# A change to a kernel

A Trainium2 kernel in raw Bass. Each change is traced through the code before it is run; then its result is given, and at the end why.

## The inputs

From the reference program:

~~~python
kernel_name = 'mk_cond_resid_d4_seqx_r4_a94a6c'
~~~

The reference program's inputs, by name, type and shape:

~~~text
x: float32 [4, 512, 256]
cond_8: float32 [4, 8]
L0_cond_skill_gate: float32 [8, 256, 1024]
L0_cond_skill_up: float32 [8, 256, 1024]
L0_cond_skill_down: float32 [8, 1024, 256]
L0_cond_shared_gate: float32 [256, 1024]
L0_cond_shared_up: float32 [256, 1024]
L0_cond_shared_down: float32 [1024, 256]
L1_cond_W_up: float32 [8, 512, 256]
L1_cond_b_up: float32 [8, 512]
L1_cond_W_gate: float32 [8, 512, 256]
L1_cond_b_gate: float32 [8, 512]
L1_cond_W_down: float32 [8, 256, 512]
L1_cond_b_down: float32 [8, 256]
L2_cond_weight: float32 [8, 256, 256]
L2_cond_mask: float32 [256, 256]
L2_cond_bias: float32 [256]
L3_cond_W_base: float32 [256, 256]
L3_cond_b_base: float32 [256]
L3_cond_As: float32 [8, 16, 256]
L3_cond_Bs: float32 [8, 256, 16]
~~~

## The kernel

This version passes the check below. Parts that the changes do not touch are left out, as marked.

~~~python
import numpy as np
import concourse.bass as bass
from concourse import mybir
from contextlib import ExitStack
F32 = mybir.dt.float32
F32R = mybir.dt.float32r
I32 = mybir.dt.int32
U32 = mybir.dt.uint32
ALU = mybir.AluOpType
ACT = mybir.ActivationFunctionType
AX = mybir.AxisListType
P = 128
B, S, D = 4, 512, 256
E = 8
I0 = 1024
H1 = 512
R = 16
KD = D // P
NQ = S // P
MLP_CHUNKS = I0 // P
CH = 3 * MLP_CHUNKS
C1 = H1 // P
# ... lines 23 to 25 left out
KIND = 2 * 3
SCALE = 1.0 / 12
# ... lines 28 to 34 stand in the diff
OUT_AT = 8
# ... lines 36 to 45 stand in the diff
    return 0 if first(b) else b * (CH + 2 * C1) - C1
def hiddens_before(b):
    return 0 if first(b) else b * (CH + C1) - C1
def splits_done(b, i):
    return b * (CH - 2) + i + 1
def tails_before(b):
    return b * 3 - 1 + len(PREPS) if not first(b) else len(PREPS)
# ... lines 53 to 65 left out
ORDER = {later: list(SCHED[later][0]) for later in SCHED}
def hidden_of(b, i):
# ... lines 68 to 79 stand in the diff
    return m - 3 if m >= 4 else m // 2 - 1
def raw_slot(p):
# ... lines 82 to 86 left out
def build(nc, t):
    ctx = ExitStack()
    with ctx:
        def sb(name, shape, dt=F32):
            return ctx.enter_context(nc.sbuf_tensor(name, shape, dt))
        def sem(name):
            return ctx.enter_context(nc.semaphore(name))
# ... lines 94 to 99 left out
        x_nat = early[:, :].rearrange("p (b q d) -> p b q d", b=B, q=NQ)
        w2_raw = early[:, :].rearrange("p (g k d) -> p g (k d)", g=E, k=KD)
        x_hi = sb("x_hi", [P, KD, B * S], F32R)
        x_lo = sb("x_lo", [P, KD, B * S], F32R)
        xs = sb("xs", [P, KD, S])
        xs_hi = sb("xs_hi", [P, KD, S], F32R)
        xs_lo = sb("xs_lo", [P, KD, S], F32R)
        hid = sb("hid", [P, 2, S])
        hid_hi = sb("hid_hi", [P, 2, S], F32R)
        hid_lo = sb("hid_lo", [P, 2, S], F32R)
        raw_up1 = sb("raw_up1", [P, C1, D])
        raw_gate1 = sb("raw_gate1", [P, C1, D])
        raw_down1 = sb("raw_down1", [P, KD, H1])
        w1_hi = sb("w1_hi", [P, C1, KIND, P], F32R)
        w1_lo = sb("w1_lo", [P, C1, KIND, P], F32R)
        a2 = sb("a2", [P, KD * D])
        a2_hi = sb("a2_hi", [P, KD * D], F32R)
        a2_lo = sb("a2_lo", [P, KD * D], F32R)
        c3 = sb("c3", [P, KD * D])
        c3_hi = sb("c3_hi", [P, KD * D], F32R)
        c3_lo = sb("c3_lo", [P, KD * D], F32R)
        ca_hi = sb("ca_hi", [P, KD * D], F32R)
        ca_lo = sb("ca_lo", [P, KD * D], F32R)
# ... lines 123 to 141 left out
        bias_all = sb("bias_all", [P, B, D])
        out_sb = sb("out_sb", [P, NQ, D])
        bias_diag = out_sb[0:B, :, :]
        ident = sb("ident", [P, P])
# ... lines 146 to 153 stand in the diff
        expo = sb("expo", [B, E])
        zsum = sb("zsum", [B, 1])
# ... lines 156 to 159 left out
        pick = sb("pick", [B, PICK])
        wsum = sb("wsum", [B, 1])
# ... lines 162 to 177 stand in the diff
        bank_b = [ctx.enter_context(nc.psum_tensor(f"bank_b{n}", [P, S], F32)) for n in range(2)]
        out0 = ctx.enter_context(nc.psum_tensor("out0", [P, KD, S], F32))
# ... lines 180 to 188 stand in the diff
        w1_in = sem("w1_in")
        rows_moved = sem("rows_moved")
        last_stored = sem("last_stored")
        const_pool = sem("const_pool")
# ... lines 193 to 197 left out
        split_hi = sem("split_hi")
        split_lo = sem("split_lo")
        a_ready = sem("a_ready")
        b_ready = sem("b_ready")
        act_ready = sem("act_ready")
        hid_ready = sem("hid_ready")
        hid_hi_ready = sem("hid_hi_ready")
        hid_lo_ready = sem("hid_lo_ready")
        down_done = sem("down_done")
        turn_lo = sem("turn_lo")
        turn_hi = sem("turn_hi")
        tail_ready = sem("tail_ready")
        tail_free = sem("tail_free")
        l3_hi = sem("l3_hi")
        x_hi_ready = sem("x_hi_ready")
        xsum_ready = sem("xsum_ready")
        xs_ready = sem("xs_ready")
        xs_hi_ready = sem("xs_hi_ready")
        xs_lo_ready = sem("xs_lo_ready")
        a2_step = sem("a2_step")
        weights_f = sem("weights_f")
        weights_hi = sem("weights_hi")
        weights_lo = sem("weights_lo")
        bias1_staged = sem("bias1_staged")
# ... lines 222 to 227 stand in the diff
                eng.wait_ge(semaphore, value)
        def batch_cols(b):
            return bass.ds(b * S, S)
        def split_slots(i):
            if i < 2:
                return res_hi[:, i], res_lo[:, i]
            s = (i - 2) % W_SLOTS
            return w_hi[:, s], w_lo[:, s]
        @block.sync
        def _(sp):
# ... lines 238 to 251 left out
            def expert_pieces(b, n):
                e = sp.value_load(chosen[0:1, bass.ds(b * 3 + n, 1)], min_val=0, max_val=E - 1)
                rows = [w[bass.ds(e, 1)].rearrange("a r c -> (a r) c") for w in skill]
                for p in range(4 * (n + 1), 4 * (n + 2)):
                    load_piece(p, splits_done(b, 2 * (p - RAW_SLOTS) + 1), *rows)
# ... lines 257 to 263 stand in the diff
                    sp.dma_start(raw[:, raw_slot(0), n:n + 2, cols],
                                 w.rearrange("(k p) i -> p k i", p=P)[:, :, cols]).then_inc(first_in[c], 16)
# ... lines 266 to 275 left out
            with sp.Fori(1, B) as b:
                for p in range(1, 4):
                    last = max(q for q in range(1, PIECES) if raw_slot(q) == raw_slot(p))
                    load_piece(p, splits_done(b - 1, 2 * last + 1), *shared)
# ... lines 280 to 286 stand in the diff
        @block.gpsimd
        def _(pool):
# ... lines 289 to 306 stand in the diff
                    .then_inc(turn_in, 16)
            pool.dma_start(a3, t["L3_cond_As"].rearrange("e r c -> (e r) c")).then_inc(l3_in, 16)
            row = lambda name: t[name].rearrange("(a n) -> a n", a=1)
            pool.dma_start(bias3_b[:, :], row("L3_cond_b_base").broadcast_to([B, D])).then_inc(rows_moved, 16)
            pool.dma_start(bias2_rows, row("L2_cond_bias").broadcast_to([P, D])).then_inc(l3_in, 16)
            pool.dma_start(bias2[:, :], t["L2_cond_bias"].rearrange("(k p) -> p k", p=P),
                           allow_slow_non_contiguous=True).then_inc(l3_in, 16)
# ... lines 314 to 319 left out
            def load_l1(b):
                e = pool.value_load(chosen[0:1, bass.ds(b * 3 + 2, 1)], min_val=0, max_val=E - 1)
                row = lambda name: t["L1_cond_" + name][bass.ds(e, 1)].rearrange("a r c -> (a r) c")
# ... lines 323 to 328 stand in the diff
                               out_sb[:, :, :]).then_inc(rows_moved, 16)
            pool.wait_ge(chosen_ready, 1)
            pool.wait_ge(tail_free, len(PREPS))
            load_l1(0)
            with pool.Fori(1, B) as b:
# ... lines 334 to 339 stand in the diff
        def _(act):
            def split(b, i):
                p = i // 2
                if i < 2:
                    act.wait_ge(first_in[i], 48)
                else:
                    act.wait_ge(raw_in[raw_slot(p)], 64 * raw_uses(b, p))
                if i >= 2:
                    if i - W_SLOTS >= 2:
                        wait(act, down_done, hiddens_before(b) + hidden_of(b, i - W_SLOTS) + 1)
                    elif not first(b):
                        last = max(c for c in range(CH) if c >= 2 and (c - i) % W_SLOTS == 0)
                        act.wait_ge(down_done, hiddens_before(b) - CH + last + 1)
                nc.scalar.activation(split_slots(i)[0], raw[:, raw_slot(p), :, (i % 2) * P:(i % 2 + 1) * P],
                                     ACT.Copy).then_inc(split_hi, 1)
            def activate(b, n, pair, func, bias=None):
# ... lines 356 to 358 left out
                nc.scalar.activation(hid[:, n % 2], bank_a[pair % 2][:, :], func, **kw).then_inc(act_ready, 1)
            def hidden_hi(b, n):
                act.wait_ge(hid_ready, hiddens_before(b) + n + 1)
                wait(act, down_done, hiddens_before(b) + n - 1)
# ... lines 363 to 370 stand in the diff
                    act.wait_ge(l3_in, 48)
                    nc.scalar.activation(a3_hi[:, :], a3, ACT.Copy).then_inc(l3_hi, 1)
                    act.wait_ge(tail_free, PREPS.index(("turn",)) + 1)
                    nc.scalar.activation(b3_y_hi[:, :], b3_y, ACT.Copy).then_inc(l3_hi, 1)
# ... lines 375 to 380 left out
            def l1_chunks(b, n0, pair0):
                for c in range(C1):
                    if c == 0:
                        act.wait_ge(bias1_staged, b)
                    activate(b, n0 + c, pair0 + c, ACT.Silu, bias1[:, c:c + 1])
                    hidden_hi(b, n0 + c)
# ... lines 387 to 397 stand in the diff
                    act.wait_ge(a_ready, pairs_before(B) + m + 1)
                    act.wait_ge(hid_lo_ready, hiddens_before(B) + last_of_slot(m))
                    nc.scalar.activation(hid[slot], bank_a[m % 2][:, 0:HALF], ACT.Silu,
                                         bias=bias1[:, m % C1:m % C1 + 1]).then_inc(act_ready, 1)
# ... lines 402 to 409 stand in the diff
                    activate(b, n, pair, ACT.Gelu_apprx_tanh)
                    if i + SPLIT_AHEAD < CH:
                        split(b, i + SPLIT_AHEAD)
                    hidden_hi(b, n)
                    if first(b) and i in PREP_AT:
                        prep_hi(PREP_AT[i])
# ... lines 416 to 421 stand in the diff
                            residual_hi(b, 1)
                    if i == C_AT:
# ... lines 424 to 445 stand in the diff
                dve.wait_ge(split_hi, splits_done(b, i))
                hi, lo = split_slots(i)
                nc.vector.tensor_tensor(lo, raw[:, raw_slot(i // 2), :, (i % 2) * P:(i % 2 + 1) * P],
                                        hi.bitcast(F32), ALU.subtract).then_inc(split_lo, 1)
            def hidden(b, n, pair, weight=None, bias=None):
                dve.wait_ge(act_ready, hiddens_before(b) + n + 1)
                dve.wait_ge(b_ready, pairs_before(b) + pair + 1)
                tile, bank = hid[:, n % 2], bank_b[pair % 2][:, :]
                if bias is not None:
                    ins = nc.vector.scalar_tensor_tensor(tile, bank, bias, tile, ALU.add, ALU.mult)
# ... lines 456 to 472 left out
            def l1_chunks(b, n0, pair0):
                for c in range(C1):
                    if c == 0:
                        dve.wait_ge(bias1_staged, b)
# ... lines 477 to 484 stand in the diff
            def a2_steps(b, i):
# ... lines 486 to 491 left out
                elif n < E:
                    ins = nc.vector.scalar_tensor_tensor(a2[:, :], w2_raw[:, n, :], mine[:, 5 + n:6 + n], a2[:, :],
                                                         ALU.mult, ALU.add)
                elif n == E:
                    ins = nc.vector.tensor_tensor(a2[:, :], a2[:, :], mask_nat[:, :], ALU.mult)
                else:
                    for k in range(KD):
                        block_k = a2[:, k * D + k * P:k * D + (k + 1) * P]
                        ins = nc.vector.tensor_tensor(block_k, block_k, ident[:, :], ALU.add)
# ... lines 501 to 503 left out
            def c3_sum(b):
                dve.wait_ge(tail_ready, tails_before(b) + product_of(b, "c"))
# ... lines 506 to 548 stand in the diff
                    dve.wait_ge(b_ready, pairs_before(B) + m + 1)
                    nc.vector.scalar_tensor_tensor(hid[slot], bank_b[m % 2][:, 0:HALF], bias1[:, C1 + c:C1 + c + 1],
                                                   hid[slot], ALU.add, ALU.mult).then_inc(hid_ready, 1)
# ... lines 552 to 575 stand in the diff
                ins.then_inc(prep_step, 1)
                dve.wait_ge(prep_step, steps[0])
            def prep(what):
# ... lines 579 to 581 left out
                if what[0] == "x":
                    for k in range(KD):
                        cols = batch_cols(what[1])
                        dve.wait_ge(x_hi_ready, 2 * what[1] + k + 1)
                        ins = nc.vector.tensor_tensor(x_lo[:, k, cols], tail[:, k, :], x_hi[:, k, cols].bitcast(F32),
                                                      ALU.subtract)
                elif what[0] == "route":
                    sums = tail[:, 0, 0:B * PICK]
                    nc.vector.tensor_copy(chosen[0:1, :].rearrange("p (b n) -> p b n", n=3),
                                          sums[0:1, :].rearrange("p (b n) -> p b n", n=PICK)[:, :, 2:5])\
# ... lines 592 to 603 stand in the diff
                        block_k = base_t[:, k, k * P:(k + 1) * P]
                        nc.vector.tensor_tensor(block_k, block_k, ident[:, :], ALU.add)
# ... lines 606 to 627 left out
            def step(ins):
                route_steps[0] += 1
                ins.then_inc(route_step, 1)
                dve.wait_ge(route_step, route_steps[0])
# ... lines 632 to 636 left out
            def route_shares():
# ... lines 638 to 646 left out
                nc.vector.tensor_copy(pick[:, 2:4], arg_p[:, 0:2])
                nc.vector.tensor_copy(pick[:, 4:5], arg_l[:, 0:1])
# ... lines 649 to 660 stand in the diff
                    if i == MLP_CHUNKS:
# ... lines 662 to 669 left out
                    if with_tail:
                        if i == 0:
# ... lines 672 to 677 stand in the diff
                            x2(b, hidden_of(b, L1_AFTER) + C1)
                        if i == OUT_AT:
# ... lines 680 to 692 stand in the diff
                        x_sum(b)
# ... lines 694 to 708 stand in the diff
            def product(out, w_hi_, w_lo_, v_hi, v_lo, start, stop):
                nc.tensor.matmul(out, w_hi_, v_hi, start=start, stop=False)
                nc.tensor.matmul(out, w_hi_, v_lo, start=False, stop=False)
                return nc.tensor.matmul(out, w_lo_, v_hi, start=False, stop=stop)
            def gate_up(b, pair, weights, v_hi, v_lo):
                hi, lo = weights
# ... lines 715 to 719 left out
            def down(b, n, weights, banks, start, stop):
# ... lines 721 to 726 left out
                for j in range(KD):
                    ins = nc.tensor.matmul(banks[:, j, :], hi[:, 4 + j], hid_lo[:, n % 2], start=False, stop=stop)
                ins.then_inc(down_done, 1)
# ... lines 730 to 736 stand in the diff
                        ins = nc.tensor.transpose(bank_a[pair % 2][:, (2 * n + k) * P:(2 * n + k + 1) * P],
                                                  w[:, c, k * P:(k + 1) * P], ident[:, :])
                ins.then_inc(a_ready, 1)
# ... lines 740 to 743 left out
            def wait_pair_free(b, pair):
                if pair >= 2:
                    what, i = ORDER[not first(b)][pair - 2]
                    if what == "turn":
                        pe.wait_ge(turn_lo, C1 * b + i + 1)
                    else:
# ... lines 750 to 760 stand in the diff
                if i == 0 and not first(b):
                    pe.wait_ge(xs_ready, 4 * (b - 1) + 2)
# ... lines 763 to 768 stand in the diff
                    pe.wait_ge(xs_lo_ready, 4 * (b - 1) + 2)
# ... lines 770 to 793 left out
            def x4_tiles(tiles, bank_of):
                for q in tiles:
                    rows = slice(q * P, (q + 1) * P)
                    for k in range(KD):
# ... lines 798 to 817 stand in the diff
                                          xs_hi[:, k, cols], xs_lo[:, k, cols], k == 0, k == KD - 1)
                        ins.then_inc(done, 1)
                def down_half(m):
                    h, c = m // C1, m % C1
                    cols, slot = slice(h * HALF, (h + 1) * HALF), half_slot(m)
                    pe.wait_ge(hid_lo_ready, hiddens_before(B) + m + 1)
# ... lines 824 to 870 stand in the diff
                                            ident[:, :])
# ... lines 872 to 884 left out
            def batch(b, with_tail):
                for i in range(CH):
# ... lines 887 to 909 left out
                    if i == C_AT:
# ... lines 911 to 926 stand in the diff
          "L1_cond_b_gate", "L1_cond_W_down", "L1_cond_b_down", "L2_cond_weight", "L2_cond_mask", "L2_cond_bias",
# ... lines 928 to 943 left out
~~~

## The check

Each version is built for the chip and then run in the instruction-level simulator with its race detector on. The run must end, and the outputs must be finite and agree with the reference within bounds. A version can fail by a data race, a semaphore race, a deadlock, NaN or inf, wrong values, a read of memory that it has not written, or a refusal by the build. The simulator fills memory that was never written with NaN and refuses most reads of bytes that still belong to an earlier tile.

## Change 1, to the kernel above

~~~diff
--- before.py
+++ after.py
@@ -28,7 +28,7 @@
 LORA_SCALE = 32.0 / R
 PICK = 5 + E
 HALF = S // 2
-PREP_AT = {1: ("route",), 2: ("x", 1), 3: ("x", 2), 4: ("x", 3), 5: ("cols",), 6: ("turn",), 8: ("bias",), 9: ("rows",)}
+PREP_AT = {1: ("route",), 2: ("x", 1), 3: ("x", 2), 4: ("x", 3), 5: ("turn",), 8: ("bias",), 9: ("rows",)}
 PREPS = [("x", 0)] + [PREP_AT[i] for i in sorted(PREP_AT)]
 L1_AFTER = 5
 X2_AT = L1_AFTER + 1
@@ -36,10 +36,12 @@
 C_AT = 11
 A_FROM = 9
 A_SPLIT_AT = A_FROM + E + 2
-CA_AT = A_SPLIT_AT + 1
+CA_AT = CH - 1
+CA_SPLIT_AT = 1
 XSUM_AT = 22
 TURN_AT = 17
 SPLIT_AHEAD = 2
+WARM = (7, 6)
 def first(b):
     return isinstance(b, int) and b == 0
 def pairs_before(b):
@@ -68,12 +70,10 @@
     return SCHED[not first(b)][1]["L0", i]
 def pair_of(b, what, i):
     return SCHED[not first(b)][0][what, i]
-ROUTE_STEPS = 15
+ROUTE_STEPS = 13
 A_STEPS = E + 3
 def product_of(b, what):
     return ("out", "c", "ca").index(what) + 1 - first(b)
-def part_of(m, halves):
-    return (slice(None), slice(None), slice(m * HALF, (m + 1) * HALF)) if halves else (slice(None), m)
 def half_slot(m):
     return slice(None), (m % 4) // 2, slice((m % 2) * HALF, (m % 2 + 1) * HALF)
 def last_of_slot(m):
@@ -146,8 +146,6 @@
         ones = sb("ones", [B, P])
         expand = sb("expand", [E, P])
         logits = sb("logits", [B, E])
-        iota_i = sb("iota_i", [B, E], I32)
-        iota_f = sb("iota_f", [B, E])
         top_l = sb("top_l", [B, 8])
         arg_l = sb("arg_l", [B, 8], U32)
         neg_max = sb("neg_max", [B, 1])
@@ -162,16 +160,13 @@
         wrec = sb("wrec", [B, 1])
         wnorm = sb("wnorm", [B, 2])
         wpart = sb("wpart", [B, 2])
-        warm = hid[:, 0, :]
-        onehot = sb("onehot", [B, E])
+        warm = hid[:, 0, 0:P]
         pick_diag = sb("pick_diag", [B, B, PICK])
         picks = sb("picks", [P, B, PICK])
         chosen = sb("chosen", [1, B * 3], I32)
-        cond_oh_t = sb("cond_oh_t", [E, 2, B])
+        cond_t = sb("cond_t", [E, B])
         y_lora = sb("y_lora", [P, B])
-        bias1_nat = raw_up1[0:E, :, :].rearrange("e c d -> e (c d)")
-        bias1_down = sb("bias1_down", [E, D])
-        bias1_all = sb("bias1_all", [P, B, 2 * C1 + KD])
+        bias1_raw = sb("bias1_raw", [P, 2 * C1 + KD])
         bias1 = sb("bias1", [P, 2 * C1 + KD])
         mine = sb("mine", [P, PICK])
         bank_a = [ctx.enter_context(nc.psum_tensor(f"bank_a{n}", [P, S], F32)) for n in range(2)]
@@ -180,9 +175,9 @@
         tail = ctx.enter_context(nc.psum_tensor("tail", [P, KD, S], F32))
         raw_in = [sem(f"raw_in{s}") for s in range(RAW_SLOTS)]
         first_in = [sem(f"first_in{c}") for c in range(2)]
-        x_in = [sem(f"x_in{b}") for b in range(B)]
+        x0_in = [sem(f"x0_in{k}") for k in range(KD)]
+        x_in = [None] + [sem(f"x_in{b}") for b in range(1, B)]
         cond_in = sem("cond_in")
-        bias1_in = sem("bias1_in")
         w2_in = sem("w2_in")
         turn_in = sem("turn_in")
         l3_in = sem("l3_in")
@@ -222,6 +217,12 @@
         mine_staged = sem("mine_staged")
         out_ready = sem("out_ready")
         warm_ready = sem("warm_ready")
+        x0_turned = sem("x0_turned")
+        bank0_done = sem("bank0_done")
+        end_hi = sem("end_hi")
+        end_f = sem("end_f")
+        end_lo = sem("end_lo")
+        end_rows = sem("end_rows")
         block = ctx.enter_context(nc.Block())
         def wait(eng, semaphore, value):
             if not (isinstance(value, int) and value <= 0):
@@ -257,7 +258,7 @@
             x_rows = t["x"].rearrange("b (p q) d -> b p q d", q=NQ)
             for k in range(KD):
                 cols = slice(k * P, (k + 1) * P)
-                sp.dma_start(x_nat[:, 0, :, cols], x_rows[0][:, :, cols]).then_inc(x_in[0], 16)
+                sp.dma_start(x_nat[:, 0, :, cols], x_rows[0][:, :, cols]).then_inc(x0_in[k], 16)
             for c in range(2):
                 cols = slice(c * P, (c + 1) * P)
                 for n, w in ((0, shared[0]), (2, shared[1])):
@@ -280,7 +281,7 @@
                 expert_pieces(b, 0)
                 expert_pieces(b, 1)
             for h in range(2):
-                sp.wait_ge(out_ready, 2 * (B - 1) + h + 1)
+                sp.wait_ge(out_ready, 2 * (B - 1) + 1 + 2 * h)
                 sp.dma_start(t["out"][B - 1].rearrange("(p q) d -> p q d", q=NQ)[:, 2 * h:2 * h + 2],
                              out_sb[:, 2 * h:2 * h + 2, :]).then_inc(last_stored, 16)
             sp.wait_ge(last_stored, 32)
@@ -289,18 +290,14 @@
             pool.dma_start(logits[:, :], t["cond_8"]).then_inc(cond_in, 16)
             nc.gpsimd.memset(ident[:, :], 0.0).then_inc(const_pool, 1)
             nc.gpsimd.memset(expand[:, :], 1.0).then_inc(const_pool, 1)
-            nc.gpsimd.iota(iota_i[:, :], pattern=[[1, E]], base=0, channel_multiplier=0).then_inc(const_pool, 1)
-            pool.wait_ge(const_pool, 3)
+            pool.wait_ge(const_pool, 2)
             nc.gpsimd.affine_select(out=ident[:, :], in_=ident[:, :], compare_op=ALU.not_equal, fill=1.0, base=0,
                                     pattern=[[-1, P]], channel_multiplier=1).then_inc(const_pool, 1)
             nc.gpsimd.affine_select(out=expand[:, :], in_=expand[:, :], compare_op=ALU.is_ge, fill=0.0, base=0,
                                     pattern=[[1, P]], channel_multiplier=-R).then_inc(const_pool, 1)
-            pool.wait_ge(const_pool, 5)
+            pool.wait_ge(const_pool, 4)
             nc.gpsimd.affine_select(out=expand[:, :], in_=expand[:, :], compare_op=ALU.is_ge, fill=0.0, base=R - 1,
                                     pattern=[[-1, P]], channel_multiplier=R).then_inc(const_pool, 1)
-            for place, name in ((bias1_nat[:, 0:H1], "b_up"), (bias1_nat[:, H1:2 * H1], "b_gate"),
-                                (bias1_down[:, :], "b_down")):
-                pool.dma_start(place, t["L1_cond_" + name]).then_inc(bias1_in, 16)
             pool.dma_start(base_nat, t["L3_cond_W_base"].rearrange("(k p) d -> p k d", p=P)).then_inc(turn_in, 16)
             for k in range(KD):
                 pool.dma_start(b3_nat[:, k], t["L3_cond_Bs"][:, k * P:(k + 1) * P, :].rearrange("e o r -> o e r"))\
@@ -323,6 +320,11 @@
                 pool.dma_start(raw_up1[:, :, :], row("W_up").rearrange("(p c) d -> p c d", c=C1)).then_inc(w1_in, 16)
                 pool.dma_start(raw_gate1[:, :, :], row("W_gate").rearrange("(p c) d -> p c d", c=C1)).then_inc(w1_in, 16)
                 pool.dma_start(raw_down1[:, :, :], row("W_down").rearrange("(j p) h -> p j h", p=P)).then_inc(w1_in, 16)
+                for n, name in enumerate(("b_up", "b_gate")):
+                    pool.dma_start(bias1_raw[:, n * C1:(n + 1) * C1], t["L1_cond_" + name][bass.ds(e, 1)]
+                                   .rearrange("a (p c) -> p (a c)", c=C1)).then_inc(w1_in, 16)
+                pool.dma_start(bias1_raw[:, 2 * C1:], t["L1_cond_b_down"][bass.ds(e, 1)].rearrange("a (j p) -> p (a j)", p=P),
+                               allow_slow_non_contiguous=True).then_inc(w1_in, 16)
             def store(b):
                 pool.wait_ge(out_ready, 2 * (b + 1))
                 pool.dma_start(t["out"][bass.ds(b, 1)].rearrange("a (p q) d -> p (a q) d", q=NQ),
@@ -334,6 +336,7 @@
                 store(b - 1)
                 pool.wait_ge(turn_hi, 2 * C1 * b)
                 pool.wait_ge(turn_lo, C1 * b)
+                pool.wait_ge(bias1_staged, b)
                 load_l1(b)
             pool.wait_ge(rows_moved, 16 * B)
         @block.scalar
@@ -363,8 +366,11 @@
                 nc.scalar.activation(hid_hi[:, n % 2], hid[:, n % 2], ACT.Copy).then_inc(hid_hi_ready, 1)
             def prep_hi(what):
                 if what[0] == "x":
-                    act.wait_ge(tail_ready, PREPS.index(what) + 1)
-                    for k in range(KD):
+                    for k in range(KD):
+                        if what[1] == 0 and k == 0:
+                            act.wait_ge(x0_turned, 1)
+                        else:
+                            act.wait_ge(tail_ready, PREPS.index(what) + 1)
                         nc.scalar.activation(x_hi[:, k, batch_cols(what[1])], tail[:, k, :], ACT.Copy)\
                             .then_inc(x_hi_ready, 1)
                 if what[0] == "bias":
@@ -387,11 +393,10 @@
             def weights_split_hi(hi, whole, ready):
                 act.wait_ge(*ready)
                 nc.scalar.activation(hi[:, :], whole, ACT.Copy).then_inc(weights_hi, 1)
-            def residual_hi(b, stage, halves=False, parts=(0, 1)):
-                for m in parts:
-                    act.wait_ge(xs_ready, 4 * (b - 1) + 2 * stage + m + 1)
-                    part = part_of(m, halves)
-                    nc.scalar.activation(xs_hi[part], xs[part], ACT.Copy).then_inc(xs_hi_ready, 1)
+            def residual_hi(b, stage):
+                for k in range(KD):
+                    act.wait_ge(xs_ready, 4 * (b - 1) + 2 * stage + k + 1)
+                    nc.scalar.activation(xs_hi[:, k], xs[:, k], ACT.Copy).then_inc(xs_hi_ready, 1)
             def last_l1():
                 for m in range(2 * C1):
                     slot = half_slot(m)
@@ -402,8 +407,8 @@
                     act.wait_ge(hid_ready, hiddens_before(B) + m + 1)
                     act.wait_ge(down_done, hiddens_before(B) + last_of_slot(m))
                     nc.scalar.activation(hid_hi[slot], hid[slot], ACT.Copy).then_inc(hid_hi_ready, 1)
-                    if m == C1 + 1:
-                        residual_hi(B, 1, True, (0,))
+                    if m == CA_SPLIT_AT:
+                        weights_split_hi(ca_hi, tail[:, 1, :], (tail_ready, tails_before(B)))
             def batch(b, with_tail):
                 for i in range(CH):
                     n, pair = hidden_of(b, i), pair_of(b, "L0", i)
@@ -416,6 +421,8 @@
                     if with_tail:
                         if i == 0:
                             residual_hi(b, 0)
+                        if i == CA_SPLIT_AT:
+                            weights_split_hi(ca_hi, tail[:, 1, :], (tail_ready, tails_before(b)))
                         if i == L1_AFTER:
                             l1_chunks(b, n + 1, pair + 1)
                         if i == X2_AT:
@@ -424,22 +431,18 @@
                         weights_split_hi(c3_hi, c3[:, :], (weights_f, b + 1))
                     if i == A_SPLIT_AT:
                         weights_split_hi(a2_hi, a2[:, :], (a2_step, A_STEPS * (b + 1)))
-                    if i == CA_AT:
-                        weights_split_hi(ca_hi, tail[:, 1, :], (tail_ready, tails_before(b) + product_of(b, "ca")))
                     if TURN_AT <= i < TURN_AT + C1:
                         turn_chunk_hi(b, i - TURN_AT)
             act.wait_ge(route_step, 3)
             nc.scalar.activation(expo[:, :], logits[:, :], ACT.Exp, bias=neg_max[:, :],
                                  accum_out=zsum[:, :]).then_inc(exp_done, 1)
+            split(0, 0)
             prep_hi(("x", 0))
-            split(0, 0)
             split(0, 1)
             batch(0, False)
             with act.Fori(1, B) as b:
                 batch(b, True)
-            residual_hi(B, 0, halves=True)
             last_l1()
-            residual_hi(B, 1, True, (1,))
         @block.vector
         def _(dve):
             def split(b, i):
@@ -477,8 +480,8 @@
                     hidden(b, n0 + c, pair0 + c, bias=bias1[:, C1 + c:C1 + c + 1])
                     hidden_lo(b, n0 + c)
             def stage_bias1(b):
-                nc.vector.tensor_copy(bias1[:, :], bias1_all[:, bass.ds(b - 1, 1)].rearrange("p a c -> p (a c)"))\
-                    .then_inc(bias1_staged, 1)
+                dve.wait_ge(w1_in, 96 * b)
+                nc.vector.tensor_copy(bias1[:, :], bias1_raw[:, :]).then_inc(bias1_staged, 1)
             def stage_mine(b):
                 nc.vector.tensor_copy(mine[:, :], picks[:, bass.ds(b, 1)].rearrange("p a c -> p (a c)"))\
                     .then_inc(mine_staged, 1)
@@ -506,43 +509,57 @@
                 nc.vector.tensor_tensor(c3[:, :], tail[:, 0, :], base_t[:, :, :].rearrange("p k d -> p (k d)"), ALU.add)\
                     .then_inc(weights_f, 1)
             def weights_split_lo(b, n, hi, lo, whole):
-                dve.wait_ge(weights_hi, 3 * b + n + 1)
+                dve.wait_ge(weights_hi, 3 * b + n)
                 nc.vector.tensor_tensor(lo[:, :], whole, hi[:, :].bitcast(F32), ALU.subtract).then_inc(weights_lo, 1)
-            def residual_lo(b, stage, halves=False, parts=(0, 1)):
-                for m in parts:
-                    dve.wait_ge(xs_hi_ready, 4 * (b - 1) + 2 * stage + m + 1)
-                    part = part_of(m, halves)
-                    nc.vector.tensor_tensor(xs_lo[part], xs[part], xs_hi[part].bitcast(F32), ALU.subtract)\
+            def residual_lo(b, stage):
+                for k in range(KD):
+                    dve.wait_ge(xs_hi_ready, 4 * (b - 1) + 2 * stage + k + 1)
+                    nc.vector.tensor_tensor(xs_lo[:, k], xs[:, k], xs_hi[:, k].bitcast(F32), ALU.subtract)\
                         .then_inc(xs_lo_ready, 1)
             def x_sum(b):
                 for k in range(KD):
                     cols = batch_cols(b)
                     nc.vector.tensor_tensor(xs[:, k], x_lo[:, k, cols].bitcast(F32), x_hi[:, k, cols].bitcast(F32),
                                             ALU.add).then_inc(xsum_ready, 1)
-            def x1(b, halves=False):
+            def x1(b):
                 dve.wait_ge(down_done, hiddens_before(b))
                 dve.wait_ge(xsum_ready, 2 * b)
-                for m in range(2):
-                    part = part_of(m, halves)
-                    nc.vector.tensor_tensor(xs[part], out0[part], xs[part], ALU.add).then_inc(xs_ready, 1)
-                residual_lo(b, 0, halves)
+                for k in range(KD):
+                    nc.vector.tensor_tensor(xs[:, k], out0[:, k, :], xs[:, k], ALU.add).then_inc(xs_ready, 1)
+                residual_lo(b, 0)
             def x2(b, n_last):
                 dve.wait_ge(down_done, hiddens_before(b) + n_last + 1)
                 for k in range(KD):
                     nc.vector.scalar_tensor_tensor(xs[:, k], tail[:, k, :], bias1[:, 2 * C1 + k:2 * C1 + k + 1],
                                                    xs[:, k], ALU.add, ALU.add).then_inc(xs_ready, 1)
                 residual_lo(b, 1)
-            def output_rows(b, h, bank):
-                row = bias_all[:, bass.ds(b - 1, 1)].broadcast_to([P, 2, D])
-                nc.vector.tensor_tensor(out_sb[:, 2 * h:2 * h + 2], bank.rearrange("p (q d) -> p q d", q=2), row,
+            def output_rows(b, q, tiles, sums):
+                row = bias_all[:, bass.ds(b - 1, 1)].broadcast_to([P, tiles, D])
+                nc.vector.tensor_tensor(out_sb[:, q:q + tiles], sums.rearrange("p (q d) -> p q d", q=tiles), row,
                                         ALU.add).then_inc(out_ready, 1)
             def output(b):
                 dve.wait_ge(tail_ready, tails_before(b) + product_of(b, "out"))
                 dve.wait_ge(rows_moved, 16 * b)
                 for h in range(2):
-                    output_rows(b, h, tail[:, h, :])
+                    output_rows(b, 2 * h, 2, tail[:, h, :])
+            def end_residual(stage, h, products, done):
+                cols, n = slice(h * HALF, (h + 1) * HALF), 2 * KD * stage + KD * h
+                def add(out, k):
+                    if stage == 0:
+                        return nc.vector.tensor_tensor(out, products[:, k, cols], xs[:, k, cols], ALU.add)
+                    return nc.vector.scalar_tensor_tensor(out, products[:, k, cols], bias1[:, 2 * C1 + k:2 * C1 + k + 1],
+                                                          xs[:, k, cols], ALU.add, ALU.add)
+                for k in range(KD):
+                    dve.wait_ge(*done[k])
+                    add(xs_hi[:, k, cols], k).then_inc(end_hi, 1)
+                for k in range(KD):
+                    add(xs[:, k, cols], k).then_inc(end_f, 1)
+                dve.wait_ge(end_hi, n + KD)
+                for k in range(KD):
+                    dve.wait_ge(end_f, n + k + 1)
+                    nc.vector.tensor_tensor(xs_lo[:, k, cols], xs[:, k, cols], xs_hi[:, k, cols].bitcast(F32),
+                                            ALU.subtract).then_inc(end_lo, 1)
             def last_tail():
-                dve.wait_ge(bias1_staged, B)
                 for m in range(2 * C1):
                     slot, c = half_slot(m), m % C1
                     dve.wait_ge(act_ready, hiddens_before(B) + m + 1)
@@ -552,24 +569,18 @@
                     dve.wait_ge(hid_hi_ready, hiddens_before(B) + m + 1)
                     nc.vector.tensor_tensor(hid_lo[slot], hid[slot], hid_hi[slot].bitcast(F32), ALU.subtract)\
                         .then_inc(hid_lo_ready, 1)
+                    if m == 0:
+                        end_residual(0, 1, out0, ((down_done, hiddens_before(B)),) * 2)
+                    if m == CA_SPLIT_AT:
+                        weights_split_lo(B, 0, ca_hi, ca_lo, tail[:, 1, :])
                     if m == C1 + 1:
-                        last_x2(0)
+                        end_residual(1, 0, tail, ((down_done, hiddens_before(B) + C1),) * 2)
+                end_residual(1, 1, out0, ((bank0_done, 2), (down_done, hiddens_before(B) + 2 * C1)))
                 dve.wait_ge(rows_moved, 16 * B)
-                last_rows(0)
-                last_x2(1)
-                last_rows(1)
-            def last_x2(h):
-                dve.wait_ge(down_done, hiddens_before(B) + (h + 1) * C1)
-                cols = slice(h * HALF, (h + 1) * HALF)
-                for k in range(KD):
-                    ins = nc.vector.scalar_tensor_tensor(xs[:, k, cols], (tail, out0)[h][:, k, cols],
-                                                         bias1[:, 2 * C1 + k:2 * C1 + k + 1], xs[:, k, cols],
-                                                         ALU.add, ALU.add)
-                ins.then_inc(xs_ready, 1)
-                residual_lo(B, 1, True, (h,))
-            def last_rows(h):
-                dve.wait_ge(tail_ready, tails_before(B) + h + 1)
-                output_rows(B, h, bank_a[h][:, :])
+                for n, (q, tiles, sums) in enumerate(((0, 2, bank_a[0][:, :]), (2, 1, bank_a[1][:, 0:D]),
+                                                      (3, 1, bank_b[1][:, 0:D]))):
+                    dve.wait_ge(end_rows, n + 1)
+                    output_rows(B, q, tiles, sums)
             steps = [0]
             def chain(ins):
                 steps[0] += 1
@@ -592,12 +603,9 @@
                         .then_inc(chosen_ready, 1)
                     chain(nc.vector.tensor_copy(picks[:, :, :].rearrange("p b n -> p (b n)"), sums))
                     stage_mine(0)
-                    ins = nc.vector.tensor_copy(cond_oh_t[:, :, :].rearrange("e n b -> e (n b)"), tail[0:E, 1, 0:2 * B])
-                elif what[0] == "cols":
-                    nc.vector.tensor_scalar(y_lora[:, :], tail[:, 0, 0:B], LORA_SCALE, None, ALU.mult)
-                    ins = nc.vector.tensor_copy(bias1_all[:, :, :],
-                                                tail[:, 1, 0:(2 * C1 + KD) * B].rearrange("p (c b) -> p b c", b=B))
+                    ins = nc.vector.tensor_copy(cond_t[:, :], tail[0:E, 1, 0:B])
                 elif what[0] == "turn":
+                    nc.vector.tensor_scalar(y_lora[:, :], tail[:, 0, D:D + B], LORA_SCALE, None, ALU.mult)
                     nc.vector.tensor_copy(b3_t[:, :], tail[:, 0, 0:D])
                     chain(nc.vector.tensor_copy(base_t[:, :, :].rearrange("p k d -> p (k d)"), tail[:, 1, :]))
                     for k in range(KD):
@@ -649,12 +657,10 @@
                 nc.vector.tensor_copy(pick[:, 5:PICK], logits[:, :])
                 step(nc.vector.scalar_tensor_tensor(pick[:, 0:2], wnorm[:, :], 1.0 - SCALE, wpart[:, :],
                                                     ALU.mult, ALU.add))
-                dve.wait_ge(const_pool, 4)
-                step(nc.vector.tensor_copy(iota_f[:, :], iota_i[:, :]))
-                step(nc.vector.tensor_scalar(onehot[:, :], iota_f[:, :], pick[:, 4:5], None, ALU.is_equal))
+                dve.wait_ge(const_pool, 3)
                 step(nc.vector.tensor_tensor(pick_diag[:, :, :], pick[:, :].unsqueeze(1).broadcast_to([B, B, PICK]),
                                              ident[0:B, 0:B].unsqueeze(2).broadcast_to([B, B, PICK]), ALU.mult))
-                assert route_steps[0] == ROUTE_STEPS
+                assert route_steps[0] == ROUTE_STEPS, route_steps
             def batch(b, with_tail):
                 for i in range(CH):
                     n, pair = hidden_of(b, i), pair_of(b, "L0", i)
@@ -672,6 +678,8 @@
                             x1(b)
                             stage_mine(b)
                             stage_bias1(b)
+                        if i == CA_SPLIT_AT:
+                            weights_split_lo(b, 0, ca_hi, ca_lo, tail[:, 1, :])
                         if i == L1_AFTER:
                             l1_chunks(b, n + 1, pair + 1)
                         if i == X2_AT:
@@ -680,13 +688,11 @@
                             output(b)
                     if i == C_AT:
                         c3_sum(b)
-                        weights_split_lo(b, 0, c3_hi, c3_lo, c3[:, :])
+                        weights_split_lo(b, 1, c3_hi, c3_lo, c3[:, :])
                     if A_FROM <= i <= A_FROM + E + 1:
                         a2_steps(b, i)
                     if i == A_SPLIT_AT:
-                        weights_split_lo(b, 1, a2_hi, a2_lo, a2[:, :])
-                    if i == CA_AT:
-                        weights_split_lo(b, 2, ca_hi, ca_lo, tail[:, 1, :])
+                        weights_split_lo(b, 2, a2_hi, a2_lo, a2[:, :])
                     if TURN_AT <= i < TURN_AT + C1:
                         turn_chunk_lo(b, i - TURN_AT)
                     if i == XSUM_AT:
@@ -694,15 +700,16 @@
             nc.vector.memset(warm, 0.0).then_inc(warm_ready, 1)
             nc.vector.memset(ones[:, :], 1.0).then_inc(const_dve, 1)
             route_maximum()
+            split(0, 0)
             prep(("x", 0))
-            split(0, 0)
             split(0, 1)
             route_shares()
             batch(0, False)
             with dve.Fori(1, B) as b:
                 batch(b, True)
+            dve.wait_ge(xsum_ready, 2 * B)
+            end_residual(0, 0, out0, ((bank0_done, 1), (down_done, hiddens_before(B))))
             stage_bias1(B)
-            x1(B, halves=True)
             last_tail()
         @block.tensor
         def _(pe):
@@ -730,7 +737,7 @@
             def turn_chunk(b, c):
                 pair = pair_of(b, "turn", c)
                 if c == 0:
-                    pe.wait_ge(w1_in, 48 * (b + 1))
+                    pe.wait_ge(w1_in, 96 * (b + 1))
                 wait_pair_free(b, pair)
                 for n, w in enumerate((raw_up1, raw_gate1)):
                     for k in range(KD):
@@ -750,11 +757,28 @@
                         pe.wait_ge(hid_ready, hiddens_before(b) + SCHED[not first(b)][1][what, i] + 1)
                 elif not first(b):
                     pe.wait_ge(hid_ready, hiddens_before(b) - 1 + pair)
+            def first_gate_up():
+                (hi, lo), cols = split_slots(0), slice(0, S)
+                banks = ((bank_a[0][:, :], 0), (bank_b[0][:, :], 2))
+                pe.wait_ge(split_hi, 1)
+                for k in range(KD):
+                    pe.wait_ge(x_hi_ready, k + 1)
+                    for bank, n in banks:
+                        nc.tensor.matmul(bank, hi[:, n + k], x_hi[:, k, cols], start=k == 0, stop=False)
+                pe.wait_ge(split_lo, 1)
+                for bank, n in banks:
+                    for k in range(KD):
+                        nc.tensor.matmul(bank, lo[:, n + k], x_hi[:, k, cols], start=False, stop=False)
+                pe.wait_ge(tail_free, 1)
+                for (bank, n), done in zip(banks, (a_ready, b_ready)):
+                    for k in range(KD):
+                        ins = nc.tensor.matmul(bank, hi[:, n + k], x_lo[:, k, cols], start=False, stop=k == KD - 1)
+                    ins.then_inc(done, 1)
             def l0_gate_up(b, i):
+                if first(b) and i == 0:
+                    return first_gate_up()
                 if i >= 2 or first(b):
                     pe.wait_ge(split_lo, splits_done(b, i))
-                if first(b) and i == 0:
-                    pe.wait_ge(tail_free, 1)
                 gate_up(b, pair_of(b, "L0", i), split_slots(i),
                         lambda k: x_hi[:, k, batch_cols(b)], lambda k: x_lo[:, k, batch_cols(b)])
             def l0_down(b, i):
@@ -763,6 +787,13 @@
                 down(b, hidden_of(b, i), split_slots(i), out0, i == 0, i == CH - 1)
             def last_down(b):
                 down(b, -1, split_slots(CH - 1), out0, False, True)
+            def last_down_banks():
+                hi, lo = split_slots(CH - 1)
+                tile = (hiddens_before(B) - 1) % 2
+                pe.wait_ge(hid_lo_ready, hiddens_before(B))
+                for j, done in ((0, bank0_done), (1, down_done)):
+                    product(out0[:, j, :], hi[:, 4 + j], lo[:, 4 + j], hid_hi[:, tile], hid_lo[:, tile], False, True)\
+                        .then_inc(done, 1)
             def l1_gate_up(b, c, pair):
                 if c == 0:
                     pe.wait_ge(turn_lo, C1 * b)
@@ -798,20 +829,32 @@
                         cols = slice(k * D, (k + 1) * D)
                         ins = product(bank_of(q), xs_hi[:, k, rows], xs_lo[:, k, rows], ca_hi[:, cols], ca_lo[:, cols],
                                       k == 0, k == KD - 1)
-                ins.then_inc(tail_ready, 1)
+                return ins
             def x4(b):
                 pe.wait_ge(xs_lo_ready, 4 * (b - 1) + 4)
-                x4_tiles(range(NQ), lambda q: tail[:, q // 2, (q % 2) * D:(q % 2 + 1) * D])
+                x4_tiles(range(NQ), lambda q: tail[:, q // 2, (q % 2) * D:(q % 2 + 1) * D]).then_inc(tail_ready, 1)
             def last_tail():
+                def first_halves():
+                    items = ((0, 0), (0, 2), (1, 0), (1, 2))
+                    place = lambda m, n: (bank_b if n else bank_a)[m][:, 0:HALF]
+                    for k in range(KD):
+                        pe.wait_ge(end_hi, k + 1)
+                        for m, n in items:
+                            if k == 0 and n == 0:
+                                pe.wait_ge(hid_ready, hiddens_before(B) + m - 1)
+                            nc.tensor.matmul(place(m, n), w1_hi[:, m, n + k], xs_hi[:, k, 0:HALF], start=k == 0, stop=False)
+                            nc.tensor.matmul(place(m, n), w1_lo[:, m, n + k], xs_hi[:, k, 0:HALF], start=False, stop=False)
+                    pe.wait_ge(end_lo, KD)
+                    for m, n in items:
+                        for k in range(KD):
+                            ins = nc.tensor.matmul(place(m, n), w1_hi[:, m, n + k], xs_lo[:, k, 0:HALF],
+                                                   start=False, stop=k == KD - 1)
+                        ins.then_inc(b_ready if n else a_ready, 1)
                 def gate_up_half(m):
                     h, c = m // C1, m % C1
                     cols = slice(h * HALF, (h + 1) * HALF)
-                    if c == 0:
-                        pe.wait_ge(xs_lo_ready, 4 * (B - 1) + h + 1)
-                    if m >= 2:
-                        pe.wait_ge(hid_ready, hiddens_before(B) + m - 1)
-                    else:
-                        pe.wait_ge(hid_ready, hiddens_before(B) + m - 1)
+                    pe.wait_ge(end_lo, KD * (h + 1))
+                    pe.wait_ge(hid_ready, hiddens_before(B) + m - 1)
                     for bank, n, done in ((bank_a, 0, a_ready), (bank_b, 2, b_ready)):
                         for k in range(KD):
                             ins = product(bank[m % 2][:, 0:HALF], w1_hi[:, c, n + k], w1_lo[:, c, n + k],
@@ -824,47 +867,58 @@
                     for j in range(KD):
                         ins = product((tail, out0)[h][:, j, cols], w1_hi[:, c, 4 + j], w1_lo[:, c, 4 + j],
                                       hid_hi[slot], hid_lo[slot], c == 0, c == C1 - 1)
+                        if m == 2 * C1 - 1 and j == 0:
+                            ins.then_inc(bank0_done, 1)
                     ins.then_inc(down_done, 1)
+                def last_x4():
+                    tiles = ((bank_a[1][:, 0:D], 2), (bank_b[1][:, 0:D], 3))
+                    rows = lambda q: slice(q * P, (q + 1) * P)
+                    for k in range(KD):
+                        cols = slice(k * D, (k + 1) * D)
+                        pe.wait_ge(end_hi, 3 * KD + k + 1)
+                        for bank, q in tiles:
+                            nc.tensor.matmul(bank, xs_hi[:, k, rows(q)], ca_hi[:, cols], start=k == 0, stop=False)
+                            nc.tensor.matmul(bank, xs_hi[:, k, rows(q)], ca_lo[:, cols], start=False, stop=False)
+                    pe.wait_ge(end_lo, 4 * KD)
+                    for bank, q in tiles:
+                        for k in range(KD):
+                            ins = nc.tensor.matmul(bank, xs_lo[:, k, rows(q)], ca_hi[:, k * D:(k + 1) * D],
+                                                   start=False, stop=k == KD - 1)
+                        ins.then_inc(end_rows, 1)
                 pe.wait_ge(turn_lo, C1 * B)
-                pe.wait_ge(weights_lo, 3 * B)
-                gate_up_half(0)
-                gate_up_half(1)
+                first_halves()
                 for m in range(2, 2 * C1):
                     gate_up_half(m)
+                    if m == 2:
+                        pe.wait_ge(weights_lo, 3 * B)
                     down_half(m - 2)
-                for h in range(2):
-                    if h:
-                        down_half(2 * C1 - 2)
-                        down_half(2 * C1 - 1)
-                    pe.wait_ge(xs_lo_ready, 4 * (B - 1) + 2 + h + 1)
-                    pe.wait_ge(hid_ready, hiddens_before(B) + 2 * C1 - 1 + h)
-                    x4_tiles((2 * h, 2 * h + 1), lambda q: bank_a[h][:, (q % 2) * D:(q % 2 + 1) * D])
+                down_half(2 * C1 - 2)
+                down_half(2 * C1 - 1)
+                pe.wait_ge(end_lo, 3 * KD)
+                x4_tiles((0, 1), lambda q: bank_a[0][:, q * D:(q + 1) * D]).then_inc(end_rows, 1)
+                last_x4()
             def prep(what):
                 use = PREPS.index(what)
                 wait(pe, tail_free, use)
                 one = lambda out, lhs, rhs: nc.tensor.matmul(out, lhs, rhs, start=True, stop=True)
                 if what[0] == "x":
                     b = what[1]
-                    pe.wait_ge(x_in[b], 16 if b else 32)
-                    for k in range(KD):
+                    if b:
+                        pe.wait_ge(x_in[b], 16)
+                    for k in range(KD):
+                        if b == 0:
+                            pe.wait_ge(x0_in[k], 16)
                         for q in range(NQ):
                             ins = nc.tensor.transpose(tail[:, k, q * P:(q + 1) * P], x_nat[:, b, q, k * P:(k + 1) * P],
                                                       ident[:, :])
+                        if b == 0 and k == 0:
+                            ins.then_inc(x0_turned, 1)
                 elif what[0] == "route":
                     pe.wait_ge(route_step, ROUTE_STEPS)
                     one(tail[:, 0, 0:B * PICK], ones[:, :], pick_diag[:, :, :].rearrange("p b n -> p (b n)"))
-                    one(tail[0:E, 1, 0:B], logits[:, :], ident[0:B, 0:B])
-                    ins = one(tail[0:E, 1, B:2 * B], onehot[:, :], ident[0:B, 0:B])
-                elif what[0] == "cols":
-                    pe.wait_ge(bias1_in, 48)
-                    one(tail[:, 0, 0:B], expand[:, :], cond_oh_t[:, 0])
-                    for c in range(2 * C1 + KD):
-                        if c < 2 * C1:
-                            part = bias1_nat[:, (c // C1) * H1:(c // C1 + 1) * H1].rearrange("e (h c) -> e c h", c=C1)[:, c % C1]
-                        else:
-                            part = bias1_down[:, (c - 2 * C1) * P:(c - 2 * C1 + 1) * P]
-                        ins = one(tail[:, 1, c * B:(c + 1) * B], part, cond_oh_t[:, 1])
+                    ins = one(tail[0:E, 1, 0:B], logits[:, :], ident[0:B, 0:B])
                 elif what[0] == "turn":
+                    one(tail[:, 0, D:D + B], expand[:, :], cond_t[:, :])
                     pe.wait_ge(turn_in, 48)
                     for j in range(KD):
                         nc.tensor.transpose(tail[:, 0, j * P:(j + 1) * P], b3_nat[:, j].rearrange("o e r -> o (e r)"),
@@ -911,16 +965,19 @@
                         c_product(b)
                     if i == CA_AT:
                         ca_product(b)
+            def warm_up(times):
+                for _ in range(times):
+                    nc.tensor.matmul(out0[:, 0, 0:P], warm, warm, start=True, stop=True)
             pe.wait_ge(warm_ready, 1)
-            for _ in range(2):
-                nc.tensor.matmul(out0[:, 0, :], warm[:, 0:P], warm, start=True, stop=True)
-            pe.wait_ge(const_pool, 6)
+            warm_up(WARM[0])
+            pe.wait_ge(const_pool, 5)
             pe.wait_ge(const_dve, 1)
             prep(("x", 0))
+            warm_up(WARM[1])
             batch(0, False)
             with pe.Fori(1, B) as b:
                 batch(b, True)
-            last_down(B)
+            last_down_banks()
             last_tail()
 INPUTS = ["x", "cond_8", "L0_cond_skill_gate", "L0_cond_skill_up", "L0_cond_skill_down", "L0_cond_shared_gate",
           "L0_cond_shared_up", "L0_cond_shared_down", "L1_cond_W_up", "L1_cond_b_up", "L1_cond_W_gate",
~~~

### Trace

1. Hunks in order.
- Constants: the "cols" prep goes (PREPS now 8 long), `CA_AT = CH - 1`, `CA_SPLIT_AT = 1`, ROUTE_STEPS 13.
- Buffers: iota, onehot and bias1_all go. `cond_t` and `bias1_raw` [P, 10] come, and `warm` shrinks to 128 columns.
- Semaphores: x0_in, x0_turned, bank0_done, end_hi, end_f, end_lo, end_rows.
- sync: per-half x0 loads; final stores wait `out_ready` at 2(B-1)+1+2h.
- gpsimd: const_pool totals 5; three bias DMAs join w1_in; a `bias1_staged` wait precedes the reload.
- ACT: x0 hi split per bank, residual_hi by k only, ca split at i=1 or m=1, tail `residual_hi` calls removed.
- DVE: `stage_bias1` copies bias1_raw; weights_lo renumbered; `end_residual` on xs, xs_hi, xs_lo; `last_tail` rewritten; order at the end changed.
- PE: first_gate_up, last_down_banks, first_halves, last_x4, merged prep, warm_up.

2. Do the weight counts agree? Batch 0 issues c3 then a2, so weights_hi is 1, 2, and the waits `3 * b + n` with n=1, 2 give 1, 2. Batch 1: ca at i=1 is 3, c3 is 4, a2 is 5, and the waits are 3, 4, 5. The last ca, with b=4 and n=0, is 12. PE waits `weights_lo, 3 * B` = 12 before the first `down_half` overwrites tail. This agrees.

3. Is ca read at the right tail count? tails_before(1) = 3-1+8 = 10, which is 8 preps plus c and ca of batch 0. The ca product is the last of each batch, so `(tail_ready, tails_before(b))` covers it. In a batch, the L1 down matmuls that overwrite tail need hid_hi of L1 hiddens, which ACT makes from the hid that DVE writes after its split at i=1. DVE's split itself waited for ACT's. The internal waits of c_product and ca_product are left out.

4. Preps. `x0_turned` follows the four transposes into tail bank 0, and ACT then reads bank 0 while PE writes bank 1: different banks, no collision. The y_lora product sits at columns 256..259 of bank 0 beside transposes at 0..255. Nothing there accumulates across instructions, so `first_mm` clearing bits does no harm. const_pool: 2 memsets, 2 selects, 1 select = 5, and PE waits 5. DVE's wait of 3 is met by the ident select, first in issue order on Pool. The route chain loses two steps, 15-2 = 13.

5. bias1_raw. Six DMAs per batch give 96, and `w1_in, 96 * (b + 1)` on PE agrees. `dve.wait_ge(w1_in, 96 * b)` before staging for b=4 is 384, all four loads landed. The reload in Pool iteration b waits `bias1_staged, b`, so the copy out of bias1_raw has finished first.

6. first_gate_up: two open groups live in bank_a[0] and bank_b[0], separate banks. hi·hi needs split_hi 1 and x_hi_ready k+1; lo·hi needs split_lo 1; hi·lo needs tail_free 1. DVE now runs `split(0, 0)` before `prep(("x", 0))`, and so does ACT. No cycle appears.

7. end_residual numbering. Calls run (0,0), (0,1), (1,0), (1,1) with n = 0, 2, 4, 6. PE's first_halves needs end_hi 1, 2 and end_lo 2. gate_up_half with h=1 needs end_lo 4. The x4 tiles 0, 1 need 6. last_x4 needs end_hi 7, 8 and end_lo 8. All match. bank0_done reaches 1 in last_down_banks and 2 at m=7, j=0, and DVE reads out0 bank 0 while PE writes bank 1. xs_hi for h=0 is overwritten in stage 1 only after down_done 108+4, past all h=0 gate/up matmuls.

8. Who orders the last write of `bias1`? Before the change the end of the DVE block ran `stage_bias1(B)`, then `x1(B, halves=True)`. ACT's `residual_hi(B, 0, halves=True)` waited for xs_ready from that x1, so ACT was behind the copy. Now DVE runs `end_residual(0, 0, ...)`, then `stage_bias1(B)`, then `last_tail()`, and ACT's residual_hi is gone.

ACT's last_l1 at m=0 executes `act.wait_ge(a_ready, pairs_before(B) + 1)` and `hid_lo_ready` at 108 + last_of_slot(0) = 108 + (0//2 - 1) = 107, then the activation with `bias=bias1[:, 0:1]`. The lines of last_l1 are all printed, and none waits on bias1_staged. The last such ACT wait is in l1_chunks, with value 3.

9. Does a_ready carry the order? PE increments it in first_halves after turn_lo, end_hi 1 and 2, end_lo 2 and hid_ready 107/108. The value end_lo 2 comes from the last instruction of `end_residual(0, 0)`, which DVE issues before `stage_bias1(B)`. A signal raised before the copy says nothing about the copy. So ACT's read of bias1 at m=0 has no ordering with DVE's write of bias1 for B=4. In likely timing the copy finishes while PE streams its matmuls, but no chain of semaphores says so.

10. Is DVE's own read ordered? The removed line is `dve.wait_ge(bias1_staged, B)` at the head of last_tail. At m=0 DVE waits act_ready 109 and b_ready, neither derived from the copy, then reads `bias1[:, C1 + c:C1 + c + 1]` as a pointer scalar. The Trainium skill's VectorE page says a same-engine read after write is not made safe by the DRAIN, and that a [P,1] operand can be read stale without a semaphore. Intervening waits and PE/ACT latency make stale data unlikely here, yet this access also lacks its completion wait. l1_chunks keeps `dve.wait_ge(bias1_staged, b)` for the same read.

11. Could a later event close step 9? For ACT at m=1 the a_ready increment can come straight after m=0's in first_halves, so it is equally uncovered. ACT's `hid_ready` 109 wait comes after the m=0 activation, so it is too late. The Pool wait on bias1_staged stops at b=3. Nothing closes it.

12. Remaining places. bank_a[0] is reused for x4 after down_half(7), whose hid_lo wait follows ACT's m=6 read. bank_a[1] and bank_b[1] are reused after end_hi 7, which follows DVE's m=7. Stores: out_ready of the last batch rises by 3, and the waits are 2·3+1 = 7 and 9, covering tile pairs (0,1) and (2,3). These close.

13. Weighing: counts, banks and weight order agree, and no deadlock appears. The one fault is the moved `stage_bias1(B)` with both orderings lost: ACT's read and DVE's read of bias1 against the copy. It is unordered on every schedule. Values would probably be right, so the forecast is that the race detector stops the run on bias1 in the last tail.

Verdict before the run: it fails with a data race (chance of passing: 12 in 100).

### Result

The version failed with a data race.

~~~text
RaceCondition: Single-core race (core 0)
READ(bias1) without proper synchronization with prior op WRITE(bias1) which is DVE instruction #497, but this READ is only synchronized with DVE instructions through #496.
Prior Instruction I-2124 : DVE TensorCopy wait:S[w1_in]>=384 out=[dt.float32@bias1_set:[[10, 128], [1, 10]]] in=[dt.float32@bias1_raw_set:[[10, 128], [1, 10]]]  update:S[bias1_staged]++1
Current Instruction I-1242 : ACT Activation wait:S[hid_lo_ready]>=107 out=[dt.float32@hid_set:[[1024, 128], [1, 256]]] in=[dt.float32@bank_a0_set:[[512, 128], [1, 256]], dt.float32@bias1_set:[[10, 128], [1, 1]], 1, 0] func=ActivationFunctionType.Silu  update:S[act_ready]++1
~~~

## Trying a fix

Steps 8 to 10 found this. The prior write, DVE #497, is `stage_bias1(B)`; the ACT Activation in `last_l1` is covered only through #496. Both readers need `bias1_staged` at B: ACT before m=0, and DVE at the head of its `last_tail`, where the change removed it.

~~~diff
--- before.py
+++ after.py
@@ -399,4 +399,5 @@
                     nc.scalar.activation(xs_hi[:, k], xs[:, k], ACT.Copy).then_inc(xs_hi_ready, 1)
             def last_l1():
+                act.wait_ge(bias1_staged, B)
                 for m in range(2 * C1):
                     slot = half_slot(m)
@@ -561,4 +562,5 @@
                                             ALU.subtract).then_inc(end_lo, 1)
             def last_tail():
+                dve.wait_ge(bias1_staged, B)
                 for m in range(2 * C1):
                     slot, c = half_slot(m), m % C1
~~~

The fourth increment of `bias1_staged` fires when the copy completes, so both waits for 4 cover every later read of `bias1`, including those in stage 1 of `end_residual`. No cycle appears: the copy needs only `w1_in` 384 and PE's `last_down_banks`, neither of which needs `last_l1`. The remaining risk is a second fault in the rewritten tail that this race hid; its printed counts agree. Chance of passing: 85 in 100.

The patched version passed the check.

The pass confirms that the two waits for `bias1_staged` at B are enough in the simulator; the patched version was not run on a chip. They cure the race and keep the later copy. The fix's "Both readers need `bias1_staged` at B" is too strong. DVE's first wait in `last_tail` is `act_ready` at 109, raised by ACT's m=0 Silu, which now waits for the copy, so ACT's wait alone orders DVE's reads too. The DVE hunk adds no order beyond that, and no run tested either hunk alone. The forecast's "needs only `w1_in` 384 and PE's `last_down_banks`" is too narrow: DVE first also waits for `xsum_ready` at 2 * B and for its own `end_hi` and `end_f`, none of which needs `last_l1` either.

## Why change 1 failed

The rule, from the race detector: a read of what another engine's compute instruction wrote needs a chain of waits that reaches the write itself or a later compute instruction or drain of the writer. ACT's `residual_hi(B, 0, halves=True)` gave it before the change, by waiting on `xs_ready` from the `x1` behind the copy.

The Trainium skill's architecture page says that the engines run in parallel and synchronise only through semaphores, so a chip lacks the order too; whether wrong biases would appear there is unclear.

The trace in hindsight. The forecast before the first run was right, and steps 8 and 9 decided it.

Step 11 is false in calling m=1 "equally uncovered". ACT waits `hid_ready` 108 + 0 + 1 = 109 after the m=0 Silu and before the m=1 Silu, and DVE issues that increment after the copy. Only the m=0 activation of ACT lacks the order.

Step 10's second fault, DVE's own read, was not reported by the run. The patched version restores its wait, so no run shows whether the check would have stopped there. Step 3 leaned on left-out waits in `c_product` and `ca_product`.

To carry over. When a staging copy is moved later on its queue, or a call whose wait came after it is removed, check for every reader engine that its first read waits, directly or through a chain of waits, on a signal that the copying engine raises when the copy or a later compute instruction or drain of its own completes (for the copying engine's own read, a wait or an explicit drain).
